# Vision transformer tower: patch tokens, gated EMA attention, expert-choice feed-forward

A Trainium2 kernel in raw Bass, and a series of changes to it. Each change is traced through the code, then its result is given.

The kernel streams image chunks through a raw ring and a staging buffer, builds patch tokens with accumulating matmuls into `TOK[0]` and `TOK[1]`, and runs 17 token groups through attention stages. Every engine walks the same `SLOT` list through `run`, in which entries marked a belong to the newer group and entries marked b to the older one, and each stage body carries its own semaphore waits. The tensor engine fills gaps between stages with token passes taken in order from `STREAM`. Chunks outside `DIRECT` copy their staged pixels by DMA into extra partitions, while the staged pixels of chunks in `DIRECT` are multiplied straight from `ST`. After the groups are done, a search picks the tokens for each expert and the expert layers run on gathered rows.

## The inputs

The reference program's inputs, by name, type and shape:

~~~text
x: float32 [128, 3, 224, 224]
L0_tok_W: float32 [128, 2352]
L0_tok_b: float32 [128]
L0_tok_class_token: float32 [1, 128]
L0_tok_pos_embed: float32 [65, 128]
L0_attn_proj_v_w: float32 [256, 128]
L0_attn_proj_v_b: float32 [256]
L0_attn_proj_mx_w: float32 [640, 128]
L0_attn_proj_mx_b: float32 [640]
L0_attn_proj_h_w: float32 [128, 256]
L0_attn_proj_h_b: float32 [128]
L0_attn_qk_weight: float32 [2, 128]
L0_attn_qk_bias: float32 [2, 128]
L0_attn_damping_factor: float32 [128, 4, 1]
L0_attn_decay_factor: float32 [128, 4, 1]
L0_attn_ema_expansion: float32 [128, 4, 1]
L0_attn_ema_kernel_proj: float32 [128, 4]
L0_attn_ema_residual_w: float32 [128]
L0_attn_rel_pos_bias_w: float32 [1023]
L0_attn_ln_w: float32 [128]
L0_attn_ln_b: float32 [128]
L0_ffn_Wr: float32 [128, 8]
L0_ffn_W1: float32 [8, 128, 512]
L0_ffn_b1: float32 [8, 512]
L0_ffn_W2: float32 [8, 512, 128]
L0_ffn_b2: float32 [8, 128]
~~~

## The kernel

This version passes the check below. Parts that the changes do not touch are left out, as marked.

~~~python
import concourse.bass as bass
from concourse import mybir
from contextlib import ExitStack
class Count:
    def __init__(self, sem, per=1):
        self.sem = sem
        self.per = per
    def done(self, n, k=None):
        return self.sem, n * self.per + (self.per if k is None else k)
def begun(n):
    return not isinstance(n, int) or n >= 0
class Group:
    def __init__(self, row, g, u, tiles, position, parity):
        self.row = row
        self.g = g
        self.u = u
        self.tiles = tiles
        self.position = position
        self.parity = parity
        self.cols = tiles * 128
def vit_tower(nc, x, tok_w, tok_b, cls_token, pos_embed, proj_v_w, proj_v_b, proj_mx_w, proj_mx_b,
              proj_h_w, proj_h_b, qk_weight, qk_bias, damping, decay, ema_expansion, ema_proj,
# ... lines 23 to 26 left out
    ALU = mybir.AluOpType
    ACT = mybir.ActivationFunctionType
    AX = mybir.AxisListType
    ds = bass.ds
    B, C, IMG, _ = x.shape
    SEQ, D = pos_embed.shape
    NP = 8
    PATCH = IMG // NP
    V = proj_v_w.shape[0]
    VC = V // 128
    QK = qk_weight.shape[1]
    HEADS = damping.shape[1]
    MAXPOS = (rel_pos_w.shape[0] + 1) // 2
    E, _, FF = w1.shape
    FC = FF // 128
    CAP = 1024
    NTOK = B * SEQ
    EPS = 1e-5
    QSCALE = QK ** -0.5
    EMA_SCALE = HEADS ** -0.5
    ROW = D + E
    SPLIT = 13
    BLOCKS = SEQ // SPLIT
    KEYS = E * SPLIT
    NKEY = BLOCKS * B
    PADS = SEQ + 1
    STEPS = 14
    ROWS = C * PATCH
    EXTRA = ROWS // 2
    KROWS = ROWS + EXTRA
    REST = 9
    PASSES = PATCH - REST
    HALF = B // 2
    NCOL = HALF * NP
    CHUNK = 16
    CHUNKS = B // CHUNK
    CCOL = CHUNK * NP
    RAWW = CHUNK * IMG
    PLANEW = PASSES * NCOL
    STAGEW = REST * 2 * CCOL
    RING = 3
    ctx = ExitStack()
    with ctx:
        def sb(name, shape, dt=F32):
            return ctx.enter_context(nc.sbuf_tensor(name, shape, dt))
        def count(name, per=1):
            return Count(ctx.enter_context(nc.semaphore(name)), per)
        XS = sb("XS", [128, 2 * PLANEW + STAGEW + RING * RAWW])
        flat = XS[:, :]
        PL = flat[:, 0:2 * PLANEW].rearrange("p (h n) -> p h n", h=2)
        AREA = REST * NCOL
        ST = flat[:, 2 * PLANEW:2 * PLANEW + STAGEW]\
            .rearrange("p (a m j r) -> p a m j r", a=2, j=REST, r=2)
        RAW = flat[:, 2 * PLANEW + STAGEW:2 * PLANEW + STAGEW + RING * RAWW].rearrange("p (a n) -> p a n", a=RING)
        WT = sb("WT", [128, PASSES, D])
        ident = sb("ident", [128, 128])
        VT = sb("VT", [128, 120])
# ... lines 84 to 97 left out
        LG = sb("LG", [128, SEQ, E])
        tokT = sb("tokT", [128, NP, B])
        H = sb("H", [128, 2, 4, D])
        X = sb("X", [128, 4, D])
        XT = sb("XT", [128, 2, 512])
        Vv = sb("Vv", [128, 4, V])
        Y = sb("Y", [128, 2, 512])
        ET = sb("ET", [128, 2, 512])
        QKT = sb("QKT", [128, 512])
        QT = sb("QT", [128, 512])
        GT = sb("GT", [128, VC, 512])
        TH = sb("TH", [128, 512])
        S = sb("S", [128, 4, 128])
        PT = QKT
        G = sb("G", [128, VC, 512])
        HR = QT
        OT = X[:, :, :].rearrange("p t n -> p (t n)")
        O = sb("O", [128, 4, D])
        XR = sb("XR", [128, 4, D])
# ... lines 117 to 128 left out
        WN = slab1[:, 0:C * PATCH * PATCH]
        WP = slab1[:, 2352:2352 + PASSES * 128].rearrange("p (t k) -> p t k", t=PASSES)
# ... lines 131 to 134 left out
        VN = slab1[:, at + 2 * V + 640:at + 2 * V + 640 + D]
        relN = slab1[:, at + 2 * V + 640 + D:at + 2 * V + 640 + 2 * D]
        flip = slab1[:, at + 2 * V + 640 + 2 * D:at + 2 * V + 640 + 3 * D]
        WQ = slab1[:, at + 2 * V + 640 + 3 * D:at + 2 * V + 640 + 3 * D + REST * 128].rearrange("p (j k) -> p j k", j=REST)
        assert at + 2 * V + 640 + 3 * D + REST * 128 <= PLANEW
        def rest_weight(j):
            return G[0:ROWS, j // 4, 128 * (j % 4):128 * (j % 4) + 128] if j < 8 else XR[0:ROWS, 0, :]
        R_TOKB, R_BV, R_BMX, R_BH, R_QKW, R_QKB, R_OMEGA, R_B1, R_B2, R_POS, R_CLS = \
            0, 1, 3, 8, 9, 11, 13, 14, 46, 54, 119
        def vcol(n):
            return VT[:, n:n + 1]
        def area(rows, half, a, m0=0, m1=NCOL // 2):
            if a < 2:
                v = PL[rows, half, AREA * a:AREA * a + AREA].rearrange("p (m j r) -> p m j r", j=REST, r=2)
            else:
                v = PL[rows, half, 2 * AREA:PLANEW].rearrange("p (m j r) -> p m j r", j=1, r=2)
            return v[:, m0:m1]
        spot = [0]
        def view(cols, dt=F32):
            a = spot[0]
            words = cols if dt != BF16 else (cols + 1) // 2
            spot[0] += words
            v = flat[:, a:a + words]
            return v if dt == F32 else v.bitcast(dt)
        W1s = view(2 * FF).rearrange("p (a f) -> p a f", a=2)
        W2s = view(2 * FF).rearrange("p (a c d) -> p a c d", a=2, c=FC)
        OW = flat[:, spot[0]:spot[0] + 2 * 8 * D].rearrange("p (a k d) -> p a k d", a=2, k=8)
        HT = flat[:, spot[0] + 2 * 8 * D:spot[0] + 2 * 8 * D + 2 * FC * 512]            .rearrange("p (a f n) -> p a f n", a=2, f=FC)
# ... lines 163 to 186 left out
        MB = view(E)
        mpick = view(E)
        mkey = view(1)
        DB = view(E * SEQ).rearrange("p (e s) -> p e s", e=E)
        EX = view(E * SEQ).rearrange("p (e s) -> p e s", e=E)
        PR = view(E * SEQ).rearrange("p (s e) -> p s e", e=E)
        sums = view(E)
        IS = view(E)
        spare = spot[0]
        LT = view(E * SEQ).rearrange("p (e s) -> p e s", e=E)
        EQ = view(E * SEQ).rearrange("p (e s) -> p e s", e=E)
        CL = view(E * SEQ).rearrange("p (e s) -> p e s", e=E)
        CQ = view(E * SEQ).rearrange("p (e s) -> p e s", e=E)
# ... lines 200 to 203 left out
        HI = view(E * PADS, BF16).rearrange("p (e s) -> p e s", e=E)
        LO = view(E * PADS, BF16).rearrange("p (e s) -> p e s", e=E)
# ... lines 206 to 213 left out
        IX = view(32)
        IDX = view(E * 8, I32).rearrange("p (e k) -> p e k", e=E)
        XG = [view(8 * ROW).rearrange("p (k r) -> p k r", k=8) for _ in range(2)]
        XG.append(flat[:, spare:spare + 8 * ROW].rearrange("p (k r) -> p k r", k=8))
        XGT = view(2 * 512).rearrange("p (a n) -> p a n", a=2)
        YT = view(2 * 512).rearrange("p (a n) -> p a n", a=2)
# ... lines 220 to 225 left out
        bank = [ctx.enter_context(nc.psum_tensor(f"bank{n}", [128, 512], F32)) for n in range(8)]
        TOK = [bank[0], bank[1]]
        TB0, TB1 = bank[2], bank[3]
        VB = [bank[4], bank[5]]
        DB0, DB1 = bank[6], bank[7]
        rows_d = nc.dram_tensor("token_rows", [NTOK, ROW], F32, kind="Internal").ap()
# ... lines 232 to 292 left out
        pe_hid, act_hid = count("pe_hid", FC), count("act_hid", FC)
        pe_y, dve_y = count("pe_y"), count("dve_y")
        pe_yt, dve_ow = count("pe_yt"), count("dve_ow")
        def unit(it):
            return 5.0 ** (6 - it % 7) * (1.0 if it < 7 else 2.0 ** -16)
        PARTS = ((0, 2), (2, E))
        CLS = Group(0, 0, None, 1, 0, 0)
        LAST = 2 * NP
        def first(gr):
            return isinstance(gr.g, int) and gr.g == 1
        def final(gr):
            return isinstance(gr.g, int) and gr.g == LAST
        def group(row, u):
            g = 2 * row + 1 + u
            return Group(row, g, u, 4, 4 * g - 3, 1 - u)
        SLOT = ["C 0 3", "w 0", "T a", "U b", "C 0 0", "Z b", "P b", "N a", "K 0", "X a", "E a", "C 0 1", "C 0 2",
                "W 0", "O b", "C 1 3", "w 1", "C 1 0", "A a", "H b", "C 1 1", "C 1 2", "W 1", "V a", "C 2 3", "w 2",
                "J b", "L b", "C 2 0", "C 2 1", "C 2 2", "W 2", "c a", "Y b", "C 3 3", "w 3", "d a", "F a", "M b",
                "D a", "I a", "C 3 0", "C 3 1", "C 3 2", "W 3", "v a", "Q b", "K 1", "S a", "R b"]
        AHEAD = 3
        DIRECT = range(3, CHUNKS)
        def passes_of(n):
            return PATCH if n in DIRECT else PASSES
        def passes_till(n):
            return sum(passes_of(m) for m in range(n))
        def shifted(n):
            return len([m for m in range(n % 2, n, 2) if m not in DIRECT])
        def chunk_of(i, u, place):
            if i == 0:
                return AHEAD + 4 * u + place if 4 * u + place <= CHUNKS - AHEAD else CHUNKS * NP
            return CHUNKS * i + 4 * u + 1 + place
        def slot(i, u, a, b, tokens):
            keep = []
            for entry in SLOT:
                s, *w = entry.split()
                if s == "K":
                    if tokens and u == 1:
                        keep.append((s, (int(w[0]), i)))
                elif s in "CWw":
                    n = chunk_of(i, u, int(w[0]))
                    if tokens and n < CHUNKS * NP:
                        keep.append((s, (n, *(int(v) for v in w[1:]))))
                else:
                    gr = a if w[0] == "a" else b
                    if gr:
                        keep.append((s, (gr,)))
            return keep
        block = ctx.enter_context(nc.Block())
        def run(eng, stages, tokens_at=None, last=True):
            def iteration(i, slots, tokens):
                for u, (a, b) in enumerate(slots):
                    for s, w in slot(i, u, a, b, tokens):
                        if s in stages:
                            stages[s](*w)
                        if tokens_at and s not in "KCWw":
                            tokens_at(s, i, a, u)
                    if tokens_at:
                        tokens_at("end", i, a, u)
            def pair(i):
                return (group(i - 1, 0), group(i - 2, 1)), (group(i - 1, 1), group(i - 1, 0))
            iteration(0, ((CLS, None), (None, None)), True)
            iteration(1, ((group(0, 0), CLS), (group(0, 1), group(0, 0))), True)
            for i in range(2, NP):
                iteration(i, pair(i), True)
            if last:
                iteration(NP, pair(NP), False)
                iteration(NP, ((None, group(NP - 1, 1)),), False)
        @block.sync
        def _(sp):
            def rows_of(k, hy, c):
                return x[CHUNK * k:CHUNK * k + CHUNK, c, ds(hy * PATCH, PATCH), :].rearrange("b p w -> p b w")
            def raw(n, c):
                return RAW[c:ROWS:C, n % RING, :].rearrange("p (b w) -> p b w", b=CHUNK)
            def load_chunk(n):
                if n < CHUNKS * NP:
                    for c in range(C):
                        sp.dma_start(raw(n, c), rows_of(n % CHUNKS, n // CHUNKS, c)).then_inc(load[n % RING].sem, 16)
            def stage_W(n):
                sp.wait_ge(*copied.done(n))
                sp.wait_ge(*staged.done(n))
                sp.sem_inc(passed_sp.sem, 1)
                load_chunk(n + RING)
# ... lines 375 to 380 left out
            def stage_M(gr):
                sp.wait_ge(*dve_M.done(gr.g, 3))
                sp.dma_start(out[:, ds(gr.position, gr.tiles), :], O[:, 0:gr.tiles, :]).then_inc(out_stored.sem, 16)
            def stage_R(gr):
                sp.wait_ge(*dve_Q.done(gr.g))
                sp.sem_inc(passed_sp.sem, 1)
                sp.dma_start(rows_v[:, ds(gr.position, gr.tiles), 0:D], XR[:, 0:gr.tiles, :]).then_inc(row_stored.sem, 16)
            run(sp, {"W": stage_W, "M": stage_M, "R": stage_R}, last=False)
            def load_experts(h, e):
                sp.dma_start(W1s[:, h, :], w1[ds(e, 1), :, :].rearrange("e d f -> d (e f)")).then_inc(w_in[h].sem, 16)
                sp.dma_start(W2s[:, h, :, :], w2[ds(e, 1), :, :].rearrange("e (c f) d -> f (e c) d", f=128))\
                    .then_inc(w_in[h].sem, 16)
            sp.wait_ge(*pe_tok.done(CHUNKS * NP - 1))
            for h in range(2):
                load_experts(h, h)
            for gr in (group(NP - 2, 1), group(NP - 1, 0), group(NP - 1, 1)):
                stage_M(gr)
                stage_R(gr)
# ... lines 399 to 407 left out
        def _(pool):
            pool.memset(ident[:, :], 0.0)
            pool.memset(flip, 0.0)
            pool.memset(neghalf[:, :], -0.5).then_inc(pool_c.sem, 1)
            pool.wait_ge(*pool_c.done(0))
            pool.affine_select(out=ident[:, :], in_=ident[:, :], compare_op=ALU.not_equal, fill=1.0, base=0,
                               pattern=[[-1, 128]], channel_multiplier=1)
            pool.affine_select(out=flip, in_=flip, compare_op=ALU.not_equal, fill=1.0, base=-127,
                               pattern=[[1, 128]], channel_multiplier=1).then_inc(const_ready.sem, 1)
            def rstd(done, per, mv, rs, gr):
                p, n = gr.parity, gr.tiles
                pool.tensor_scalar(rs[:, p, 0:n], mv[:, p, 0:n, 1], EPS, None, ALU.add).then_inc(done.sem, 1)
                pool.wait_ge(*done.done(gr.g, 1))
                pool.tensor_tensor(rs[:, p, 0:n], rs[:, p, 0:n], neghalf[:, 0:n], ALU.pow).then_inc(done.sem, 1)
            def stage_N(gr):
                pool.wait_ge(*dve_T.done(gr.g))
                pool.sem_inc(passed.sem, 1)
                rstd(pool_N, 2, mvA, rsA, gr)
            def stage_X(gr):
                pool.wait_ge(*dve_N.done(gr.g))
                h = H[:, gr.parity, 0:gr.tiles, :]
                pool.tensor_tensor(h, h, lnb[:, :].unsqueeze(1).to_broadcast([128, gr.tiles, D]), ALU.add)\
                    .then_inc(pool_B.sem, 1)
            def later_constants():
                pool.wait_ge(*pe_tok.done(CHUNKS * NP - 1))
                pool.memset(ones, 1.0)
                pool.memset(low, 1.0)
# ... lines 435 to 440 left out
                pool.memset(begin[:, 1, 2:4], -0.5 * 2.0 ** -16)
                pool.iota(digit, pattern=[[1, 4]], base=1, channel_multiplier=0, allow_small_or_imprecise_dtypes=True)
                pool.iota(io32, pattern=[[0, PADS // 2], [1, 32], [0, 2]], base=0, channel_multiplier=0,
                          allow_small_or_imprecise_dtypes=True)
                pool.iota(ioP, pattern=[[1, PADS]], base=0, channel_multiplier=0, allow_small_or_imprecise_dtypes=True)
                pool.iota(iob, pattern=[[0, 1]], base=0, channel_multiplier=1, allow_small_or_imprecise_dtypes=True)\
                    .then_inc(pool_c.sem, 1)
                pool.wait_ge(*pool_c.done(1))
# ... lines 449 to 467 left out
            def stage_Y(gr):
                pool.wait_ge(*dve_L.done(gr.g))
                pool.sem_inc(passed.sem, 1)
                rstd(pool_L, 2, mvB, rsB, gr)
            def stage_M(gr):
                pool.wait_ge(*dve_M.done(gr.g))
                pool.sem_inc(passed.sem, 1)
                rstd(pool_M, 2, mvC, rsC, gr)
            def stage_C(n, piece):
                if piece < C:
                    return
                pool.wait_ge(*load[n % RING].done(n // RING))
                pool.sem_inc(passed.sem, 1)
                if begun(n - 2):
                    if n - 2 in DIRECT:
                        pool.wait_ge(*pe_tok.done(n - 2))
                    else:
                        pool.wait_ge(*extras[n % 2].done(shifted(n - 2)))
                    pool.sem_inc(passed.sem, 1)
                px = RAW[0:ROWS, n % RING, :].rearrange("p (m r q) -> p m r q", r=2, q=PATCH)
                pool.tensor_copy(ST[0:ROWS, n % 2, :, :, :].rearrange("p m j r -> p m r j"), px[:, :, :, PASSES:PATCH])\
                    .then_inc(staged.sem, 1)
            def stage_w(n):
                if n in DIRECT:
                    return
                k = n % CHUNKS
                m0 = CCOL // 2 * (k % 4)
                pool.wait_ge(*staged.done(n))
                if begun(n - CHUNKS):
                    pool.wait_ge(*pe_tok.done(n - CHUNKS))
                for a in range(2):
                    pool.dma_start(area(slice(ROWS, KROWS), k // 4, a, m0, m0 + CCOL // 2),
                                 ST[EXTRA * a:EXTRA * a + EXTRA, n % 2, :, :, :]).then_inc(extras[n % 2].sem, 16)
            for n in range(AHEAD):
                stage_C(n, C)
                stage_w(n)
            pool.wait_ge(*consts_done.done(0))
            run(pool, {"C": stage_C, "w": stage_w, "N": stage_N, "X": stage_X, "H": stage_H, "Y": stage_Y, "M": stage_M})
            pool.wait_ge(*mb_ready.done(0))
            pool.tensor_tensor(DB, MB.unsqueeze(2).to_broadcast([128, E, SEQ]),
# ... lines 508 to 526 left out
            def scatter(e, half):
                if e and half == 0:
                    pool.wait_ge(*scattered.done(e - 1))
                pool.wait_ge(*dve_ow.done(2 * e + half))
# ... lines 531 to 550 left out
        def _(act):
# ... lines 552 to 554 left out
            for v, row, n in vectors:
                src = v.rearrange("(a n) -> a n", n=128) if len(v.shape) == 1 else \
                    v.rearrange("a (k n) -> (a k) n", n=128)
                act.dma_start(VN[row:row + n, :], src).then_inc(v_loaded.sem, 16)
            act.dma_start(WvN, proj_v_w.rearrange("(k p) d -> p k d", p=128)).then_inc(m_loaded.sem, 16)
            act.dma_start(WmN, proj_mx_w.rearrange("(k p) d -> p k d", p=128)).then_inc(m_loaded.sem, 16)
            act.dma_start(WhN, proj_h_w).then_inc(m_loaded.sem, 16)
            for n, v in enumerate((damping, decay, ema_expansion)):
                act.dma_start(ema_in[:, n, :], v.rearrange("d h o -> d (h o)")).then_inc(c_loaded.sem, 16)
            act.dma_start(ema_in[:, 3, :], ema_proj).then_inc(c_loaded.sem, 16)
# ... lines 565 to 570 left out
            def stage_C(n, piece):
# ... lines 572 to 574 left out
                if piece == 0:
                    act.wait_ge(*load[n % RING].done(n // RING))
                    if begun(n - CHUNKS):
                        act.wait_ge(*pe_tok.done(n - CHUNKS))
                px = RAW[0:ROWS, n % RING, :].rearrange("p (m r q) -> p m r q", r=2, q=PATCH)
                m0 = CCOL // 2 * (k % 4)
                ins = act.activation(
                    area(slice(0, ROWS), k // 4, piece, m0, m0 + CCOL // 2).rearrange("p m j r -> p m r j"),
                    px[:, :, :, REST * piece:min(REST * piece + REST, PASSES)], ACT.Copy)
                if piece == C - 1:
                    ins.then_inc(copied.sem, 1)
            def first_copy(n):
                for piece in range(C):
                    stage_C(n, piece)
            def evacuate(n, dst, src):
                act.wait_ge(*pe_pro.done(n))
                act.activation(dst, src, ACT.Copy).then_inc(pro_evac.sem, 1)
            wt = WT[:, :, :].rearrange("p t k -> p (t k)")
            first_copy(0)
            evacuate(0, VT[:, :], bank[5][:, 0:120])
            evacuate(0, WvT[:, :], bank[5][:, 128:384])
            evacuate(1, WmT[:, 0:4, :].rearrange("p k d -> p (k d)"), bank[6][:, :])
            evacuate(2, WmT[:, 4, :], bank[7][:, 0:128])
            evacuate(2, WhT[:, :, :].rearrange("p k d -> p (k d)"), bank[7][:, 128:384])
            first_copy(1)
            for n in range(4):
                evacuate(3 + n, wt[0:KROWS, 512 * n:512 * n + 512], bank[n][0:KROWS, :])
            evacuate(7, wt[0:KROWS, 2048:2304], bank[4][0:KROWS, 0:256])
            evacuate(7, wt[0:ROWS, 2304:2432], bank[4][0:ROWS, 256:384])
            act.wait_ge(*c_loaded.done(0))
            act.activation(ema_t[:, 0:2, :], ema_in[:, 0:2, :], ACT.Exp, scale=-1.0).then_inc(pro_sig.sem, 1)
            evacuate(8, relb[:, :], bank[7][:, 384:512])
            evacuate(9, G[0:ROWS, 0, :], bank[5][0:ROWS, :])
            evacuate(10, G[0:ROWS, 1, :], bank[6][0:ROWS, :])
            evacuate(11, XR[0:ROWS, 0, :], bank[2][0:ROWS, 0:128])
            first_copy(2)
            act.wait_ge(*consts_done.done(0))
            def copy(dst, src, done):
                act.activation(dst, src, ACT.Copy).then_inc(done.sem, 1)
            def ps3(b, gr):
                return b[:, 0:gr.cols].rearrange("p (t n) -> p t n", n=128)
            def stage_T(gr):
                act.wait_ge(*pe_T.done(gr.g))
                if begun(gr.g - 2):
                    act.wait_ge(*pool_B.done(gr.g - 2))
                if begun(gr.g - 2):
                    act.wait_ge(*dve_M.done(gr.g - 2))
                copy(H[:, gr.parity, 0:gr.tiles, :], ps3(TB0, gr), act_T)
            def stage_X(gr):
                act.wait_ge(*pe_X.done(gr.g))
                if begun(gr.g - 2):
                    act.wait_ge(*dve_H.done(gr.g - 2))
                copy(XT[:, gr.parity, 0:gr.cols], TB1[:, 0:gr.cols], act_X)
            def stage_E(gr):
                n, p = gr.cols, gr.parity
                act.wait_ge(*act_X.done(gr.g))
                if begun(gr.g - 2):
                    act.wait_ge(*pe_H.done(gr.g - 2))
                act.activation(ET[:, gr.parity, 0:n], XT[:, p, 0:n], ACT.Copy, scale=vcol(R_OMEGA)).then_inc(act_E.sem, 1)
            def stage_F(gr):
                n, p = gr.cols, gr.parity
                act.wait_ge(*dve_E.done(gr.g))
                act.activation(ET[:, gr.parity, 0:n], ET[:, gr.parity, 0:n], ACT.Relu).then_inc(relu_E.sem, 1)
# ... lines 638 to 673 left out
            def stage_P(gr):
                act.wait_ge(*pe_P.done(gr.g))
                act.wait_ge(*pe_S.done(gr.g))
                copy(PT[:, 0:gr.cols], TB0[:, 0:gr.cols], act_P)
            def stage_H(gr):
                n = gr.cols
                act.wait_ge(*pe_H.done(gr.g))
                if begun(gr.g - 1):
                    act.wait_ge(*pe_S.done(gr.g))
                act.activation(HR[:, 0:n], DB1[:, 0:n], ACT.Relu, bias=derived[:, 2:3]).then_inc(act_H.sem, 1)
# ... lines 684 to 690 left out
            def stage_Q(gr):
                act.wait_ge(*pe_Q.done(gr.g))
                act.wait_ge(*pe_L.done(gr.g))
                copy(X2T[:, 0:gr.tiles, :], ps3(TB0, gr), act_Q)
            def stage_R(gr):
                n = gr.tiles
                act.wait_ge(*pe_R.done(gr.g))
                lg = TB1[:, 0:n * E].rearrange("p (t e) -> p t e", e=E)
                copy(LG[:, gr.position:gr.position + n, :], lg, act_R)
# ... lines 700 to 702 left out
            def below(it, j):
                keys = key if it < 7 else key2
                return act.activation(seen[0:KEYS, j, :], keys[0:KEYS, :], ACT.Sign, bias=cand[0:KEYS, j:j + 1],
                                      scale=-1.0, accum_out=cnt[0:KEYS, j:j + 1])
# ... lines 707 to 718 left out
            def transposed(n, h):
                act.wait_ge(*pe_gt.done(n))
                if begun(n - 2):
                    act.wait_ge(*pe_hid.done(n - 2))
                copy(XGT[:, h, :], bank[1][:, :], act_gt)
# ... lines 724 to 738 left out
        def _(dve):
            steps = [0]
            def chain(ins):
                steps[0] += 1
                ins.then_inc(dve_pro.sem, 1)
                dve.wait_ge(*dve_pro.done(steps[0] - 1))
# ... lines 745 to 747 left out
            def rows(t0, t1, k0, k1):
                return WP[:, t0:t1, k0:k1].rearrange("o t (p c) -> o t p c", c=C)
# ... lines 750 to 766 left out
            chain(dve.tensor_scalar(nbv[:, :], nbv[:, :], -1.0, None, ALU.mult))
            dve.wait_ge(*pro_evac.done(0))
            chain(dve.tensor_scalar(derived[:, 0:1], vcol(R_QKW), QSCALE, None, ALU.mult))
            chain(dve.tensor_scalar(derived[:, 1:2], vcol(R_QKB), QSCALE, None, ALU.mult))
# ... lines 771 to 775 left out
            def normalise(dst, src, mv, rs, gr):
                for t in range(gr.tiles):
                    last = dve.tensor_scalar(dst(t), src(t), mv[:, gr.parity, t, 0:1], rs[:, gr.parity, t:t + 1],
                                             ALU.subtract, ALU.mult)
                return last
# ... lines 781 to 797 left out
            def stage_T(gr):
                dve.wait_ge(*act_T.done(gr.g))
                if begun(gr.g - 2):
                    dve.wait_ge(*dve_M.done(gr.g - 2))
                statistics(lambda t: H[:, gr.parity, t, :], mvA, dve_T, gr, 1)
# ... lines 803 to 823 left out
            def scan(gr, h):
                n, p = gr.cols, gr.parity
                dve.tensor_tensor_scan(Y[:, h % 2, 0:n], qdec[:, h, 0:n], XT[:, p, 0:n], 0.0, ALU.mult, ALU.add)\
                    .then_inc(dve_E.sem, 1)
            def add(gr, h, done):
                n, p = gr.cols, gr.parity
                dve.wait_ge(*dve_E.done(gr.g, done))
                dve.scalar_tensor_tensor(out=ET[:, gr.parity, 0:n], in0=Y[:, h % 2, 0:n], scalar=ema_c[:, h:h + 1],
                                         in1=ET[:, gr.parity, 0:n], op0=ALU.mult, op1=ALU.add).then_inc(dve_E.sem, 1)
# ... lines 833 to 841 left out
            def stage_c(gr):
                dve.wait_ge(*dve_E.done(gr.g, 4))
                scan(gr, 2)
                add(gr, 2, 5)
            def stage_d(gr):
                scan(gr, 3)
                add(gr, 3, 7)
# ... lines 849 to 879 left out
            def stage_J(gr):
                n, p = gr.cols, gr.parity
                if gr.g == LAST - 1:
                    dve.wait_ge(*pe_tok.done(CHUNKS * NP - 1))
                    dve.tensor_reduce(pick, ident[:, 0:KEYS].rearrange("p (c e) -> p e c", e=E), AX.X, ALU.add)\
                        .then_inc(picked.sem, 1)
# ... lines 886 to 889 left out
                dve.wait_ge(*dve_H.done(gr.g, 1))
                dve.wait_ge(*pe_X.done(gr.g if final(gr) else gr.g + 1))
                dve.scalar_tensor_tensor(out=OT[:, 0:n], in0=HR[:, 0:n], scalar=0.5, in1=XT[:, p, 0:n],
                                         op0=ALU.mult, op1=ALU.add).then_inc(dve_H.sem, 1)
            def stage_Y(gr):
                dve.wait_ge(*act_L.done(gr.g))
                if begun(gr.g - 2):
                    dve.wait_ge(*pool_L.done(gr.g - 2))
                dve.wait_ge(*dve_T.done(gr.g if final(gr) else gr.g + 1))
                statistics(lambda t: O[:, t, :], mvB, dve_L, gr, 1)
            def stage_M(gr):
# ... lines 901 to 913 left out
            def stage_Q(gr):
                dve.wait_ge(*pool_M.done(gr.g))
                if begun(gr.g - 1):
                    dve.wait_ge(*row_stored.done(gr.g - 1))
                normalise(lambda t: XR[:, t, 0:D], lambda t: O[:, t, :], mvC, rsC, gr)\
                    .then_inc(dve_Q.sem, 1)
# ... lines 920 to 922 left out
            def link(ins):
                fsteps[0] += 1
                ins.then_inc(dve_f.sem, 1)
                dve.wait_ge(*dve_f.done(fsteps[0] - 1))
            EARLY = SEQ - 4
# ... lines 928 to 949 left out
            J, BEG = digit[0:KEYS, :], begin[0:KEYS, :, :]
            CA, AW, BS, TM = cand[0:KEYS, :], away[0:KEYS, :], base[0:KEYS, :], times[0:KEYS, :]
            TM4 = TM.to_broadcast([KEYS, 4])
            def digits(out, first, rest, it):
                return dve.scalar_tensor_tensor(out=out, in0=first, scalar=unit(it), in1=rest, op0=ALU.mult, op1=ALU.add)
# ... lines 955 to 1006 left out
            CB = bank[2][:, 256:256 + E]
            def flat2(t, a, b):
                return t[:, a:b, :].rearrange("p e s -> p (e s)")
            def compares(part):
                a, b = PARTS[part]
                line = CB[:, a:b].unsqueeze(2).to_broadcast([128, b - a, SEQ])
                dve.tensor_tensor(LT[:, a:b, :], DB[:, a:b, :], line, ALU.is_lt)
                dve.tensor_tensor(EQ[:, a:b, :], DB[:, a:b, :], line, ALU.is_equal).then_inc(compared.sem, 1)
            def scans(part):
                a, b = PARTS[part]
                dve.wait_ge(*compared.done(part))
                dve.tensor_tensor_scan(flat2(CL, a, b), flat2(restart, a, b), flat2(LT, a, b), 0.0, ALU.mult, ALU.add)
                dve.tensor_tensor_scan(flat2(CQ, a, b), flat2(restart, a, b), flat2(EQ, a, b), 0.0, ALU.mult, ALU.add)\
                    .then_inc(scanned.sem, 1)
# ... lines 1021 to 1042 left out
                def over(v):
                    return v.rearrange("p (q r) -> p q r", r=2).unsqueeze(2).to_broadcast([128, PADS // 2, 32, 2])
# ... lines 1045 to 1059 left out
            def index_lists(e):
                dve.wait_ge(*pe_I.done(e))
                dve.tensor_copy(IDX[:, e, :], bank[0][:, 64:72]).then_inc(idx_ready.sem, 1)
# ... lines 1063 to 1069 left out
            def result(n, h, e):
                dve.wait_ge(*pe_y.done(n))
                if begun(n - 2):
                    dve.wait_ge(*pe_yt.done(n - 2))
                dve.tensor_scalar(YT[:, h, :], bank[7][:, :], VT[:, ds(R_B2 + e, 1)], None, ALU.add)\
                    .then_inc(dve_y.sem, 1)
# ... lines 1076 to 1104 left out
            for n in range(1, 2 * E):
                e, half = divmod(n, 2)
                if n > 1:
                    result(n - 1, 1 - half, (n - 1) // 2)
                if half and e + 3 < E:
                    token_index(e + 3)
                if not half and e + 2 < E:
                    index_lists(e + 2)
                if n > 1:
                    weigh(n - 1, 1 - half, (n - 1) // 2 % 2, (n - 1) // 2)
                if half and e + 1 < E:
                    values(e + 1)
                if half and e + 4 < E:
                    one_hots(e + 4)
            result(2 * E - 1, 1, E - 1)
            weigh(2 * E - 1, 1, 1, E - 1)
        @block.tensor
        def _(pe):
            pe.wait_ge(*const_ready.done(0))
            pe.wait_ge(*v_loaded.done(0))
            pe.wait_ge(*m_loaded.done(0))
            pe.transpose(bank[5][:, 0:120], VN[0:120, :], ident[0:120, 0:120])
            for k in range(VC):
                last = pe.transpose(bank[5][:, 128 + 128 * k:256 + 128 * k], WvN[:, k, :], ident[:, :])
            last.then_inc(pe_pro.sem, 1)
            for k in range(4):
                last = pe.transpose(bank[6][:, 128 * k:128 * k + 128], WmN[:, k, :], ident[:, :])
            last.then_inc(pe_pro.sem, 1)
            pe.transpose(bank[7][:, 0:128], WmN[:, 4, :], ident[:, :])
            for k in range(VC):
                last = pe.transpose(bank[7][:, 128 + 128 * k:256 + 128 * k], WhN[:, 128 * k:128 * k + 128], ident[:, :])
            last.then_inc(pe_pro.sem, 1)
            pe.wait_ge(*wp_ready.done(0))
            for n in range(4):
                for k in range(4):
                    last = pe.transpose(bank[n][0:KROWS, 128 * k:128 * k + 128], WP[:, 4 * n + k, 0:KROWS], ident[:, :])
                last.then_inc(pe_pro.sem, 1)
            for k in range(2):
                pe.transpose(bank[4][0:KROWS, 128 * k:128 * k + 128], WP[:, 16 + k, 0:KROWS], ident[:, :])
            pe.transpose(bank[4][0:ROWS, 256:384], WP[:, 18, 0:ROWS], ident[:, :]).then_inc(pe_pro.sem, 1)
            pe.wait_ge(*c_loaded.done(0))
            pe.wait_ge(*pro_evac.done(4))
            pe.matmul(bank[7][:, 384:512], flip, relN, start=True, stop=True).then_inc(pe_pro.sem, 1)
            pe.wait_ge(*pro_evac.done(2))
            pe.wait_ge(*wq_ready.done(0))
            for h, (b, j0, j1, c0) in enumerate(((5, 0, 4, 0), (6, 4, 8, 0), (2, 8, 9, 0))):
                if b == 2:
                    pe.wait_ge(*pro_evac.done(7))
                for j in range(j0, j1):
                    last = pe.transpose(bank[b][0:ROWS, c0 + 128 * (j - j0):c0 + 128 * (j - j0) + 128], WQ[:, j, 0:ROWS], ident[:, :])
                last.then_inc(pe_pro.sem, 1)
            pe.wait_ge(*pro_evac.done(11))
            pe.wait_ge(*consts_done.done(0))
            STREAM = [(n, t) for n in range(CHUNKS * NP) for t in range(passes_of(n))]
            def token_pass(p):
                n, t = STREAM[p]
                i, k = divmod(n, CHUNKS)
                half, m0, c0 = k // 4, CCOL // 2 * (k % 4), CCOL * (k % 4)
                if t == 0:
                    pe.wait_ge(*copied.done(n))
                    if n in DIRECT:
                        pe.wait_ge(*staged.done(n))
                    else:
                        pe.wait_ge(*extras[n % 2].done(shifted(n)))
                    if k % 4 == 0 and begun(i - 1):
                        pe.wait_ge(*dve_K[half].done(i - 1))
                rows = slice(0, KROWS if t < 2 * REST and n not in DIRECT else ROWS)
                if t < PASSES:
                    weights, pixels = WT[rows, t, :], area(rows, half, t // REST, m0, m0 + CCOL // 2)[:, :, t % REST, :]
                else:
                    weights, pixels = rest_weight(t - PASSES), ST[rows, n % 2, :, t - PASSES, :]
                ins = pe.matmul(TOK[half][:, c0:c0 + CCOL], weights, pixels, start=(t == 0), stop=(t == passes_of(n) - 1))
                if t == passes_of(n) - 1:
                    ins.then_inc(pe_tok.sem, 1)
            FILL = {"T": 15, "P": 4, "V": 15, "L": 21, "D": 4, "I": 17}
            FILL_CLS = {"T": 2, "X": 3, "V": 4, "D": 5, "I": 6}
            place = [0]
            def tokens_until(n, end):
                while n and place[0] < end:
                    token_pass(place[0])
                    place[0] += 1
                    n -= 1
            UNREAD = {"T": 12, "P": 3, "V": 8, "L": 18, "I": 4}
            UNREAD_LAST = {"P": 3, "H": 12, "L": 36}
            def tokens_after(s, i, a, u):
                if i == NP:
                    for _ in range((UNREAD if a else UNREAD_LAST).get(s, 0)):
                        pe.matmul(TOK[1][:, 0:128], WT[0:KROWS, 0, :], ident[0:KROWS, :], start=True, stop=True)
                    return
                end = passes_till(CHUNKS * i + 4 * u + (4 if i or u else 6))
                if a is CLS and s in FILL_CLS:
                    tokens_until(end, passes_till(FILL_CLS[s]))
                elif s == "end":
                    tokens_until(end, end)
                elif a is not CLS:
                    tokens_until(FILL.get(s, 0), end)
            tokens_until(PASSES, PASSES)
            pe.wait_ge(*pro_evac.done(14))
            def tile(t, gr, n):
                return t[:, 128 * n:128 * n + 128]
            def stage_T(gr):
                if first(gr):
                    pe.wait_ge(*act_T.done(0))
                elif begun(gr.g - 2):
# ... lines 1209 to 1212 left out
                for t in range(gr.tiles):
                    last = pe.transpose(tile(TB0, gr, t), tokT[:, (gr.u or 0) * 4 + t, :], ident[:, :])
                last.then_inc(pe_T.sem, 1)
            def stage_X(gr):
# ... lines 1217 to 1221 left out
                for t in range(gr.tiles):
                    last = pe.transpose(tile(TB1, gr, t), X[:, t, :], ident[:, :])
                last.then_inc(pe_X.sem, 1)
            def stage_V(gr):
                pe.wait_ge(*act_X.done(gr.g))
                xt = XT[:, gr.parity, :]
                for k in range(2):
                    if begun(gr.g - 1):
                        pe.wait_ge(*dve_O.done(gr.g - 1, k + 1))
                    if gr.tiles == 1:
                        last = pe.matmul(VB[k][:, 0:128], xt[:, 0:128], WvT[:, 128 * k:128 * k + 128],
                                         start=True, stop=True)
                    else:
                        for t in range(2):
                            a = 128 * (2 * k + t)
                            last = pe.matmul(VB[k][:, V * t:V * t + V], xt[:, a:a + 128], WvT[:, :],
                                             start=True, stop=True)
                    last.then_inc(pe_V.sem, 1)
            def stage_D(gr):
# ... lines 1241 to 1243 left out
                if begun(gr.g - 1):
                    pe.wait_ge(*dve_S.done(gr.g - 1, 1))
                pe.matmul(DB0[:, 0:n], WmT[:, 1, :], et, start=True, stop=True).then_inc(pe_D.sem, 1)
                if begun(gr.g - 1):
                    pe.wait_ge(*act_H.done(gr.g - 1))
                pe.matmul(DB1[:, 0:n], WmT[:, 2, :], et, start=True, stop=True).then_inc(pe_D.sem, 1)
            def stage_I(gr):
                n = gr.cols
                et = ET[:, gr.parity, 0:n]
                pe.wait_ge(*act_D.done(gr.g, 1))
                pe.matmul(DB0[:, 0:n], WmT[:, 3, :], et, start=True, stop=True).then_inc(pe_D.sem, 1)
                pe.wait_ge(*act_D.done(gr.g, 2))
                pe.matmul(DB1[:, 0:n], WmT[:, 0, :], et, start=True, stop=True).then_inc(pe_D.sem, 1)
            def stage_S(gr):
                pe.wait_ge(*act_A.done(gr.g))
# ... lines 1259 to 1262 left out
            def stage_P(gr):
                pe.wait_ge(*dve_Z.done(gr.g))
                pe.wait_ge(*(act_Q.done(gr.g - 1) if final(gr) else act_T.done(gr.g + 1)))
                for t in range(gr.tiles):
                    last = pe.transpose(tile(TB0, gr, t), S[:, t, :], ident[:, :])
                last.then_inc(pe_P.sem, 1)
# ... lines 1269 to 1284 left out
            def stage_L(gr):
                pe.wait_ge(*dve_H.done(gr.g))
                pe.wait_ge(*(act_R.done(gr.g - 1) if final(gr) else act_X.done(gr.g + 1)))
                for t in range(gr.tiles):
                    last = pe.transpose(tile(TB1, gr, t), tile(OT, gr, t), ident[:, :])
                last.then_inc(pe_L.sem, 1)
# ... lines 1291 to 1296 left out
            def stage_R(gr):
# ... lines 1298 to 1302 left out
                if gr.g == LAST - 1:
                    pe.wait_ge(*dve_K[0].done(NP - 1))
                    pe.wait_ge(*act_R.done(LAST - 3))
                    for j in range(BLOCKS - 1):
# ... lines 1307 to 1311 left out
            pe.wait_ge(*max_part.done(0))
            pe.transpose(bank[2][0:E, 0:128], mpart, ident[:, :]).then_inc(max_T.sem, 1)
            pe.wait_ge(*dve_K[1].done(NP - 1))
            pe.wait_ge(*act_R.done(LAST))
            pe.transpose(bank[1][0:KEYS, 0:128], LG[:, SPLIT * (BLOCKS - 1):SEQ, :].rearrange("p s e -> p (s e)"), ident[:, :]).then_inc(keys_T.sem, 1)
            pe.wait_ge(*max_all.done(0))
            pe.transpose(bank[2][:, 128:128 + E], mall[0:E, :].to_broadcast([E, 128]), ident[0:E, 0:E])\
                .then_inc(max_B.sem, 1)
            pe.wait_ge(*pool_f.done(0))
            for it in range(STEPS):
                pe.wait_ge(*cnt_d.done(it))
                pe.wait_ge(*cnt_a.done(it))
                pe.matmul(bank[3][0:KEYS, 0:4], blk, cnt, start=True, stop=True).then_inc(cnt_summed.sem, 1)
                if it == 8:
                    pe.wait_ge(*w_in[0].done(0))
                if 8 <= it < STEPS - 1:
                    pe.matmul(bank[6][:, :], ident[:, :], W1s[:, 0, :], start=True, stop=True)
                if it == 3:
                    pe.wait_ge(*sums_ready.done(0))
                    pe.matmul(bank[4][:, 0:E], ones, sums, start=True, stop=True).then_inc(sums_B.sem, 1)
            pe.wait_ge(*cut_ready.done(0))
            pe.transpose(bank[2][:, 256:256 + KEYS], cut[0:KEYS, :].bitcast(F32).to_broadcast([KEYS, 128]),
                         ident[0:KEYS, 0:KEYS]).then_inc(cut_B.sem, 1)
            def offsets(part):
                a, b = PARTS[part]
# ... lines 1337 to 1363 left out
            def hidden(n, half, h, j):
                pe.wait_ge(*w_in[h].done(j))
                pe.wait_ge(*act_gt.done(n))
                for f in range(FC):
                    if begun(n - 1):
                        pe.wait_ge(*act_hid.done(n - 1, f + 1))
                    pe.matmul(bank[3 + f][:, :], W1s[:, h, 128 * f:128 * f + 128], XGT[:, half, :],
                              start=True, stop=True).then_inc(pe_hid.sem, 1)
            def result(n, half, h):
                if n:
# ... lines 1374 to 1389 left out
            def warm(n):
                for _ in range(n):
                    pe.matmul(bank[6][:, :], ident[:, :], W1s[:, 0, :], start=True, stop=True)
# ... lines 1393 to 1422 left out
_INS = ['x', 'L0_tok_W', 'L0_tok_b', 'L0_tok_class_token', 'L0_tok_pos_embed', 'L0_attn_proj_v_w',
# ... lines 1424 to 1428 left out
def kernel(**inputs):
# ... lines 1430 to 1434 left out
    for name in _INS:
        a = np.ascontiguousarray(inputs[name])
        arrays[f"in_{name}"] = a
        args.append(nc.dram_tensor(f"in_{name}", a.shape, mybir.dt.from_np(a.dtype), kind="ExternalInput").ap())
    shape = (inputs['x'].shape[0],) + tuple(inputs['L0_tok_pos_embed'].shape)
    out = nc.dram_tensor("out_0", shape, mybir.dt.float32, kind="ExternalOutput").ap()
# ... lines 1441 to 1444 left out
~~~

## The check

Each version is built for the chip and then run in the instruction-level simulator with its race detector on. The run must end, and the outputs must be finite and agree with the reference within bounds. A version can fail by a data race (a PSUM bank conflict among them), a semaphore race, a deadlock, NaN or inf, wrong values, a read of memory that it has not written, or a refusal by the build. The simulator fills memory that was never written with NaN and refuses most reads of bytes that still belong to an earlier tile.

## Change 1, to the kernel above

~~~diff
--- before.py
+++ after.py
@@ -344,9 +344,9 @@
                     for s, w in slot(i, u, a, b, tokens):
                         if s in stages:
                             stages[s](*w)
-                        if tokens_at and s not in "KCWw":
+                        if tokens_at and tokens and s not in "KCWw":
                             tokens_at(s, i, a, u)
-                    if tokens_at:
+                    if tokens_at and tokens:
                         tokens_at("end", i, a, u)
             def pair(i):
                 return (group(i - 1, 0), group(i - 2, 1)), (group(i - 1, 1), group(i - 1, 0))
~~~

The change calls `tokens_at` only when `tokens` is true, so the tensor engine's unread matmuls into `TOK[1]` in the final iterations are no longer issued. Two things are to be checked: whether every pass of `STREAM` has been issued by the last iteration that has `tokens` true, and whether no later read or semaphore wait depends on the omitted matmuls into `TOK[1]`.

`CHUNKS` and `NP` are both 8, and every slot with `tokens` true closes with `tokens_at("end", i, a, u)`, which calls `tokens_until(end, end)`. The last such slot is i = 7, u = 1, where `end` is `passes_till(64)`, the whole of `STREAM`. Only the two `iteration(NP, ..., False)` calls lose their `tokens_at` calls, and there `tokens_after` returned before it reached any `token_pass`. No pass is dropped, and `pe_tok` still reaches 64.

The omitted `pe.matmul(TOK[1][:, 0:128], ...)` carries no `then_inc`, so no semaphore counts it. It had `start=True, stop=True`, so no open accumulation group loses a term. `slot` keeps a K entry only with `tokens`, so `K 1` last runs at i = 7.

`TOK[1]` is `bank[1]`. After the loop the tensor engine transposes `LG` into `bank[1][0:KEYS, 0:128]`, and the copy of `bank[1][:, :]` into `XGT` waits for `pe_gt` and spans 512 columns, of which the omitted matmuls touched 128. Nothing waits for them or reads them.

Verdict: it passes the check.

Result: the version passed the check.

## Change 2, on top of change 1

~~~diff
--- before.py
+++ after.py
@@ -305,10 +305,10 @@
         def group(row, u):
             g = 2 * row + 1 + u
             return Group(row, g, u, 4, 4 * g - 3, 1 - u)
-        SLOT = ["C 0 3", "w 0", "T a", "U b", "C 0 0", "Z b", "P b", "N a", "K 0", "X a", "E a", "C 0 1", "C 0 2",
+        SLOT = ["S b", "C 0 3", "w 0", "T a", "U b", "C 0 0", "Z b", "P b", "N a", "K 0", "X a", "E a", "C 0 1", "C 0 2",
                 "W 0", "O b", "C 1 3", "w 1", "C 1 0", "A a", "H b", "C 1 1", "C 1 2", "W 1", "V a", "C 2 3", "w 2",
                 "J b", "L b", "C 2 0", "C 2 1", "C 2 2", "W 2", "c a", "Y b", "C 3 3", "w 3", "d a", "F a", "M b",
-                "D a", "I a", "C 3 0", "C 3 1", "C 3 2", "W 3", "v a", "Q b", "K 1", "S a", "R b"]
+                "D a", "I a", "C 3 0", "C 3 1", "C 3 2", "W 3", "v a", "Q b", "R b", "K 1"]
         AHEAD = 3
         DIRECT = range(3, CHUNKS)
         def passes_of(n):
@@ -606,7 +606,7 @@
             evacuate(8, relb[:, :], bank[7][:, 384:512])
             evacuate(9, G[0:ROWS, 0, :], bank[5][0:ROWS, :])
             evacuate(10, G[0:ROWS, 1, :], bank[6][0:ROWS, :])
-            evacuate(11, XR[0:ROWS, 0, :], bank[2][0:ROWS, 0:128])
+            evacuate(11, XR[0:ROWS, 0, :], bank[4][0:ROWS, 384:512])
             first_copy(2)
             act.wait_ge(*consts_done.done(0))
             def copy(dst, src, done):
@@ -1147,9 +1147,7 @@
             pe.matmul(bank[7][:, 384:512], flip, relN, start=True, stop=True).then_inc(pe_pro.sem, 1)
             pe.wait_ge(*pro_evac.done(2))
             pe.wait_ge(*wq_ready.done(0))
-            for h, (b, j0, j1, c0) in enumerate(((5, 0, 4, 0), (6, 4, 8, 0), (2, 8, 9, 0))):
-                if b == 2:
-                    pe.wait_ge(*pro_evac.done(7))
+            for h, (b, j0, j1, c0) in enumerate(((5, 0, 4, 0), (6, 4, 8, 0), (4, 8, 9, 384))):
                 for j in range(j0, j1):
                     last = pe.transpose(bank[b][0:ROWS, c0 + 128 * (j - j0):c0 + 128 * (j - j0) + 128], WQ[:, j, 0:ROWS], ident[:, :])
                 last.then_inc(pe_pro.sem, 1)
@@ -1176,7 +1174,7 @@
                 ins = pe.matmul(TOK[half][:, c0:c0 + CCOL], weights, pixels, start=(t == 0), stop=(t == passes_of(n) - 1))
                 if t == passes_of(n) - 1:
                     ins.then_inc(pe_tok.sem, 1)
-            FILL = {"T": 15, "P": 4, "V": 15, "L": 21, "D": 4, "I": 17}
+            FILL = {"T": 15, "P": 4, "V": 13, "L": 20, "D": 4, "I": 16, "Q": 4}
             FILL_CLS = {"T": 2, "X": 3, "V": 4, "D": 5, "I": 6}
             place = [0]
             def tokens_until(n, end):
@@ -1184,13 +1182,7 @@
                     token_pass(place[0])
                     place[0] += 1
                     n -= 1
-            UNREAD = {"T": 12, "P": 3, "V": 8, "L": 18, "I": 4}
-            UNREAD_LAST = {"P": 3, "H": 12, "L": 36}
             def tokens_after(s, i, a, u):
-                if i == NP:
-                    for _ in range((UNREAD if a else UNREAD_LAST).get(s, 0)):
-                        pe.matmul(TOK[1][:, 0:128], WT[0:KROWS, 0, :], ident[0:KROWS, :], start=True, stop=True)
-                    return
                 end = passes_till(CHUNKS * i + 4 * u + (4 if i or u else 6))
                 if a is CLS and s in FILL_CLS:
                     tokens_until(end, passes_till(FILL_CLS[s]))
~~~

The change runs stage S at the start of the next slot, puts R before `K 1`, rebalances `FILL`, deletes the `UNREAD` code, and routes the ninth rest weight through `bank[4]`. Two things are to be checked: whether the transpose into `bank[4]` is safely ordered against the evacuations of that bank, and whether `QKT`, `QT` and `DB0` keep each group's data until its S is done.

The eighth `pe_pro` increment closes the `WP` transposes into `bank[4]`. The two `evacuate(7, ...)` calls wait for it and read `bank[4]`, and they are the tenth and eleventh `pro_evac` increments. Between those transposes and that of the ninth rest weight, the tensor engine waits on `pro_evac` only through `done(4)` and `done(2)`, five and three increments. The ninth rest weight then goes into `bank[4][0:ROWS, 384:512]` with neither evacuation awaited.

Columns 384:512 are disjoint from 0:384, but rows 0 to 83 share three quadrants with the readers' rows. The Trainium skill's page "PSUM — Partial Sum Buffer" forbids two engines on one bank and quadrant at once, disjoint columns included. The scalar engine can be reading `bank[4]` while this transpose writes it.

Across slots, `S b` still stands ahead of every entry of the next group. `stage_P` and `stage_H` wait for `pe_S.done(gr.g)` before they write `QKT` and `QT`, and `stage_D` waits for `dve_S.done(gr.g - 1, 1)` before `DB0`. That place holds; the unordered `bank[4]` accesses are a data race.

Verdict: it fails with a data race.

Result: the version failed with a data race.

~~~text
PsumBankConflict: PSUM bank conflict (core 0): Activation READ(bank4) and the earlier PE WRITE(bank4) both use PSUM bank 4, partitions 0-31, and nothing orders them: the earlier instruction is PE instruction #39 and engine Activation is only synchronized with PE instructions through #29. Two engines may not access one 2048-byte PSUM bank within the same 32-partition quadrant at the same time, reads included and whether or not their bytes overlap (here partitions 0-83 on PE and 0-125 on Activation): the bank is one single-ported RAM per partition and the hardware does not arbitrate. On trn2 the NEFF runs to completion and NRT reports TRAINIUM_NC_ERROR_TYPE_PSUM_COLLISION (NRT_EXEC_COMPLETED_WITH_ERR, code 1004), a colliding read can return corrupted data and a colliding Activation or DVE write is mostly dropped; measured for every pairing of a PE write, an Activation read or write and a DVE read or write in one block, clean across quadrants and across banks. Order the two with a semaphore wait, or put them on different banks. (neuron-cc's scheduler fences such pairs, in a pass concourse does not run; Tile serializes the accesses to each PSUM bank.)
[cut]
~~~

## Change 3, on top of change 1

This one passes the check and is taken as given; later changes start from it.

~~~diff
--- before.py
+++ after.py
@@ -1184,13 +1184,7 @@
                     token_pass(place[0])
                     place[0] += 1
                     n -= 1
-            UNREAD = {"T": 12, "P": 3, "V": 8, "L": 18, "I": 4}
-            UNREAD_LAST = {"P": 3, "H": 12, "L": 36}
             def tokens_after(s, i, a, u):
-                if i == NP:
-                    for _ in range((UNREAD if a else UNREAD_LAST).get(s, 0)):
-                        pe.matmul(TOK[1][:, 0:128], WT[0:KROWS, 0, :], ident[0:KROWS, :], start=True, stop=True)
-                    return
                 end = passes_till(CHUNKS * i + 4 * u + (4 if i or u else 6))
                 if a is CLS and s in FILL_CLS:
                     tokens_until(end, passes_till(FILL_CLS[s]))
~~~

## Change 4, on top of change 3

~~~diff
--- before.py
+++ after.py
@@ -305,10 +305,10 @@
         def group(row, u):
             g = 2 * row + 1 + u
             return Group(row, g, u, 4, 4 * g - 3, 1 - u)
-        SLOT = ["C 0 3", "w 0", "T a", "U b", "C 0 0", "Z b", "P b", "N a", "K 0", "X a", "E a", "C 0 1", "C 0 2",
+        SLOT = ["S b", "C 0 3", "w 0", "T a", "U b", "C 0 0", "Z b", "P b", "N a", "K 0", "X a", "E a", "C 0 1", "C 0 2",
                 "W 0", "O b", "C 1 3", "w 1", "C 1 0", "A a", "H b", "C 1 1", "C 1 2", "W 1", "V a", "C 2 3", "w 2",
                 "J b", "L b", "C 2 0", "C 2 1", "C 2 2", "W 2", "c a", "Y b", "C 3 3", "w 3", "d a", "F a", "M b",
-                "D a", "I a", "C 3 0", "C 3 1", "C 3 2", "W 3", "v a", "Q b", "K 1", "S a", "R b"]
+                "D a", "I a", "C 3 0", "C 3 1", "C 3 2", "W 3", "v a", "Q b", "R b", "K 1"]
         AHEAD = 3
         DIRECT = range(3, CHUNKS)
         def passes_of(n):
@@ -1176,7 +1176,7 @@
                 ins = pe.matmul(TOK[half][:, c0:c0 + CCOL], weights, pixels, start=(t == 0), stop=(t == passes_of(n) - 1))
                 if t == passes_of(n) - 1:
                     ins.then_inc(pe_tok.sem, 1)
-            FILL = {"T": 15, "P": 4, "V": 15, "L": 21, "D": 4, "I": 17}
+            FILL = {"T": 15, "P": 4, "V": 13, "L": 20, "D": 4, "I": 16, "Q": 4}
             FILL_CLS = {"T": 2, "X": 3, "V": 4, "D": 5, "I": 6}
             place = [0]
             def tokens_until(n, end):
~~~

The change runs stage S for a group at the start of the next slot, puts R before `K 1`, and redistributes the token passes in `FILL`, with four now after Q. Two things are to be checked: whether `QKT`, `QT` and `DB0` keep each group's data until its S is done, and whether every semaphore wait can still be met under the engines' new stage orders.

A slot used to close "v a", "Q b", "K 1", "S a", "R b"; now R precedes `K 1`, and the next slot opens with `S b` on that same group. Read across slots, S still stands ahead of every entry of the following group. Only `CLS` waits a whole slot longer, and that slot, `(None, None)`, holds C, w, W, K and token passes into bank 1. `stage_P` writes `QKT` and `stage_H` writes `QT` behind `pe_S.done(gr.g)`, and `stage_D` writes `DB0` behind `dve_S.done(gr.g - 1, 1)`. All three keep their data.

R overtakes only `K 1` and S. Its printed waits are `pe_R`, `dve_Q` and, for group 15, `dve_K[0].done(NP - 1)` and `act_R.done(LAST - 3)`, both from iteration 7.

`FILL` still sums to 76, the 4 × 19 passes of a slot from iteration 1 on. Each pass keeps its place or moves later, so its `copied` and `extras` waits get easier. The last four still precede `K 1`, and C and w wait for `pe_tok.done(n - CHUNKS)`, finished in an earlier slot. No circle forms.

Verdict: it passes the check.

Result: the version passed the check.
